# A change to a kernel

A Trainium2 kernel in raw Bass. Each change is traced through the code before it is run; then its result is given, and at the end why.

## The inputs

From the reference program:

~~~python
kernel_name = 'mk_gnn_ffn_d1_gnn_r32_635c2d'
~~~

The reference program's inputs, by name, type and shape:

~~~text
x: float32 [10000, 512]
src: int32 [5000]
dst: int32 [5000]
edge_type_2: int32 [5000]
L0_gnn_basis1: float32 [30, 512, 512]
L0_gnn_att1: float32 [2, 30]
L0_gnn_gate_w1: float32 [2, 512, 1]
L0_gnn_root1: float32 [512, 512]
L0_gnn_bias1: float32 [512]
L0_gnn_basis2: float32 [30, 512, 512]
L0_gnn_att2: float32 [2, 30]
L0_gnn_gate_w2: float32 [2, 512, 1]
L0_gnn_root2: float32 [512, 512]
L0_gnn_bias2: float32 [512]
L0_ffn_gate_w: float32 [8, 512]
L0_ffn_gate_b: float32 [8]
L0_ffn_sw1: float32 [2, 64, 512]
L0_ffn_sb1: float32 [2, 64]
L0_ffn_sw2: float32 [2, 512, 64]
L0_ffn_sb2: float32 [2, 512]
L0_ffn_rw1: float32 [8, 64, 512]
L0_ffn_rb1: float32 [8, 64]
L0_ffn_rw2: float32 [8, 512, 64]
L0_ffn_rb2: float32 [8, 512]
~~~

## The kernel

This version passes the check below. Parts that the changes do not touch are left out, as marked.

~~~python
from contextlib import ExitStack
import concourse.bass as bass
from concourse import mybir
F32 = mybir.dt.float32
F32R = mybir.dt.float32r
I32 = mybir.dt.int32
I16 = mybir.dt.int16
ALU = mybir.AluOpType
ACT = mybir.ActivationFunctionType
AX_X = mybir.AxisListType.X
P = 128
EPS = 1e-5
class Pos:
    def __init__(self, k, i=None, step=0):
        self.k, self.i, self.step = k, i, step
    def __add__(self, n):
        return Pos(self.k + n, self.i, self.step)
    def times(self, a, b=0):
        c = a * self.k + b
        return c if self.i is None else self.i * (a * self.step) + c
    def div(self, n):
        assert self.step % n == 0
        return Pos(self.k // n, self.i, self.step // n)
    def mod(self, n):
        assert self.step % n == 0
        return self.k % n
def wait(eng, sem, value):
    if not isinstance(value, int) or value > 0:
        eng.wait_ge(sem, value)
def gnn_moe_kernel(nc, x, src, dst, etype, basis, att, gate_w, root, bias,
                   moe_gate_wT, moe_gate_b, w1T, sb1, rb1, w2T, sb2, rb2, out):
    N, H = x.shape
    E = src.shape[0]
    KC = H // P
    QT = 4
    NB = basis[0].shape[0]
    R = att[0].shape[0]
    NE = rb1.shape[0]
    FH = w1T.shape[1]
    FC = FH // P
    NT = N // P + 1
    TAIL = N - P
    NG = NT // 2
    assert N % P and NT == 2 * NG + 1 and NT % 8 == 7
    PW = 2 * P
    NPAIR = (E + R * (PW - 1)) // PW
    ET = 2 * NPAIR
    assert NPAIR % 2 == 1
    ER, EC = 125, E // 125
    ISUB = 120 // NB
    BP = NB * ISUB
    BMAIN = BP // 16 * 16
    CS = P // 4
    EARLY = 28
    TURN_AT, REPEATS_AT, W_SPLIT_AT = 34, 42, [68, 64]
    LEADS = {19: -4, 15: -3, 11: -2, 0: -1}
    TRASH = N
    NQ = N // (4 * P) + 1
    QLAST = 3
    LATE, LATE2 = 5, 11
    NA, NC = NT - LATE, NT - LATE2
# ... lines 62 to 64 left out
    SA, SB, SL, SC, SD, SE = "A", "B", "late A", "C", "D", "late C"
    FORMED = [0, 2]
    y1 = nc.dram_tensor("y1", (N + PW, H), F32, kind="Internal").ap()
    z = nc.dram_tensor("z", (N + PW, H), F32, kind="Internal").ap()
    records = nc.dram_tensor("records", (P * ET + P * EC, 2), I32, kind="Internal").ap()
    src_rows = nc.dram_tensor("src_rows", (ET, P), I16, kind="Internal").ap()
    w_dram = [nc.dram_tensor(f"w_dram{l}", (R * ISUB, P, H), F32, kind="Internal").ap() for l in range(2)]
    ctx = ExitStack()
    with ctx:
        base = nc.sbuf_base + (-nc.sbuf_base) % 64
        top = [base]
        def place(name, shape, dt=F32, at=None):
            size = 2 if dt == I16 else 4
            for n in shape[1:]:
                size *= n
            if at is None:
                at = top[0]
                top[0] = at + size + (-size) % 32
            return nc.alloc_sbuf_tensor_at(name, shape, dt, offset=at), at + size + (-size) % 32
        def sb(name, shape, dt=F32):
            return place(name, shape, dt)[0]
# ... lines 86 to 88 left out
        before = sb("before", [P, P])
# ... lines 90 to 216 left out
        bank = [ctx.enter_context(nc.psum_tensor(f"bank{i}", [P, 512], F32)) for i in range(8)]
        tpb, outb, wb, cnt = bank[0:2], bank[2:4], bank[4:6], bank[6]
        downb = [*wb, *tpb]
        def sem(name):
            return ctx.enter_context(nc.semaphore(name))
# ... lines 222 to 279 left out
        s_qag = sem("group_mean_and_variance")
        s_qrs = sem("group_rstd")
        s_rt = sem("router_step")
        s_stw = sem("expert_weights_loaded")
# ... lines 284 to 288 left out
        s_xr = [sem(f"x_loaded{i}") for i in range(2)]
        s_zx = sem("z_plus_x")
        s_qst = sem("group_stats")
        s_qn = sem("group_normalised")
# ... lines 293 to 312 left out
        def wait_apart(eng, sem, value):
            wait(eng, sem, value)
            if not isinstance(value, int):
                eng.sem_inc(s_apart[0 if eng.engine == mybir.EngineType.DVE else 1], 1)
        def phase_of(S):
            for name, t0, t1 in ((SA, 0, NA), (SL, NA, NT), (SC, 0, NC), (SE, NC, NT)):
                if START[name] + t0 <= S < START[name] + t1:
                    return name, S - START[name]
            return None, 0
        START = {SA: A0, SB: B0, SL: L0 - NA, SC: C0, SD: D0, SE: E0 - NC}
        NODES_BEFORE = {SA: 0, SL: 0, SC: NT, SE: NT}
        PAIRS_BEFORE = {SB: 0, SD: NPAIR}
        LAYER = {SA: 0, SB: 0, SL: 0, SC: 1, SD: 1, SE: 1}
        LAST = {SA: NA - 1, SC: NC - 1}
        STORES = [[(n // 2 + 1 - i) // 2 for i in range(2)] for n in (NA, NC)]
        def stored(i, layer):
            return 16 * sum(STORES[l][i] for l in range(layer + 1))
        def buffer_free(i, gg):
            return gg.div(2).times(16, 16 * (STORES[0][i] - (NG + 1) // 2) if gg.k > NG else 0)
        class Step:
            def __init__(self, phase, t):
                self.phase, self.t = phase, t
                self.layer = LAYER[phase]
                self.T = t + START[phase]
                self.n = t + NODES_BEFORE[phase]
                self.g = t.div(2)
                self.gg = t.div(2) + (NG + 1) * self.layer
        class Pair:
            def __init__(self, phase, u):
                self.phase, self.u = phase, u
                self.layer = LAYER[phase]
                self.T = START[phase] + 2 * u
                self.U = PAIRS_BEFORE[phase] + u
                self.e = 2 * self.U
                self.two = 2 * (self.U % 2)
                self.own = 1 - u % 2
        def scattered(eng, layer):
            for j in range(2):
                eng.wait_ge(s_scat[j], 16 * NPAIR * (layer + 1))
        def pair_at(phase, u):
            return Pair(phase, u) if 0 <= u < NPAIR else None
        def later(st, ahead):
            if st.t.i is not None:
                return Step(st.phase, st.t + ahead)
            name, k = phase_of(st.T.k + ahead)
            return Step(name, Pos(k)) if name == st.phase else None
        def lead_in(st):
            left = LAST[st.phase] - st.t.k if st.phase in LAST else -1
            if st.t.i is None and left in LEADS:
                return (SB if st.phase == SA else SD), LEADS[left]
            return None
# ... lines 364 to 373 left out
        LATE_DMAS = (LATE + 1) // 2
        def chunk_end(layer):
            return 2 * (CS - FORMED[layer])
        def w_step(st):
            if st.phase not in LAST or st.t.mod(2) == 0 or (st.t.i is None and st.t.k >= chunk_end(st.layer)):
                return None
            return st.t.div(2) + (FORMED[st.layer] + CS * st.layer)
        def pair_rows(table, g, tiles):
            if tiles == 1:
                return table[TAIL:N, :].rearrange("(p j) d -> p j d", j=1)
            pairs = table[0:2 * P * NG, :].rearrange("(g p j) d -> g p j d", p=P, j=2)
            if g.i is None:
                return pairs[g.k]
            return pairs[bass.ds(g.times(1), 1)].rearrange("g p j d -> p (g j) d")
        late_steps = [Step(SL, Pos(t)) for t in range(NA, NT)]
        late2_steps = [Step(SE, Pos(t)) for t in range(NC, NT)]
        LATE2_PAIRS = range(NC // 2, NG)
        def late2_buffer(g):
            k = (g - NC // 2) % 4
            return (yout[:, k % 2, :, :], k) if k < 2 else ((xn_a, late_out)[k - 2][:, :, :], k)
        def late2_added(eng):
            for k in range(5):
                eng.wait_ge(s_late2[k], 16 * (len(LATE2_PAIRS[k::4]) if k < 4 else 1))
        def is_tail(st):
            return st.t.i is None and st.t.k == NT - 1
        def walk_groups(eng, group):
            for q in range(4):
                group(Pos(q))
            with eng.Fori(1, NQ // 4 - 1) as i:
                for k in range(4):
                    group(Pos(k, i, 4))
            for q in range(NQ - 4, NQ):
                group(Pos(q))
        def tiles_of(q):
            return QLAST if q.i is None and q.k == NQ - 1 else QT
        def missing(q):
            return q.i is None and q.k >= NQ
        block = ctx.enter_context(nc.Block())
        @block.sync
        def _(sp):
            def load_pair(phase, g):
                gg = g + (NG + 1) * LAYER[phase]
                tiles = 1 if g.i is None and g.k == NG else 2
                table = x if phase == SA else y1
                sp.dma_start(xin[:, gg.mod(4), 0:tiles, :], pair_rows(table, g, tiles)).then_inc(s_xin[gg.mod(4)], 16)
            def load_basis(layer, c):
                rows = basis[layer].rearrange("b (s i) o -> (b s) i o", s=ISUB)
                sl = slice(4 * c.k, 4 * c.k + 4) if c.i is None else bass.ds(c.times(4), 4)
                cg = c + CS * layer
                for q in (slice(0, BMAIN), slice(BMAIN, BP)):
                    sp.dma_start(basis_t[q, cg.mod(2), :, :], rows[q, sl, :]).then_inc(s_bin[cg.mod(2)], 16)
# ... lines 425 to 473 left out
            def store_pair(phase, g):
                gg = g + (NG + 1) * LAYER[phase]
                tiles = 1 if g.i is None and g.k == NG else 2
                n = g.times(2, tiles + NODES_BEFORE[phase])
                wait(sp, s_y, n)
                table = y1 if phase == SA else z
                assert tiles == 2
                sp.dma_start(pair_rows(table, g, tiles), yout[:, gg.mod(2), 0:tiles, :]).then_inc(s_ystore[gg.mod(2)], 16)
            def zero_late_rows(layer):
                for table, r in zero_rows[layer]:
                    n = min(P, N + PW - r)
                    sp.dma_start(table[r:r + n, :], zeros[0:n, :]).then_inc(s_zero_rows, 16)
            def flush_stores(phase):
                store_pair(phase, Pos(LAST[phase] // 2))
            def load_experts():
                sp.wait_ge(s_mm, D0)
                sp.dma_start(stage_w1[:], w1T.rearrange("(k p) f -> p k f", p=P)).then_inc(s_stw, 16)
                sp.dma_start(stage_w2[:], w2T.rearrange("(c p) d -> p c d", p=P)).then_inc(s_stw, 16)
# ... lines 492 to 523 left out
            def q_rows(table, q):
                if q.i is None and q.k == NQ - 1:
                    return table[N - QLAST * P:N, :].rearrange("(p j) d -> p j d", j=QLAST)
                groups = table[0:QT * P * (NQ - 1), :].rearrange("(q p j) d -> q p j d", p=P, j=QT)
                if q.i is None:
                    return groups[q.k]
                return groups[bass.ds(q.times(1), 1)].rearrange("q p j d -> p (q j) d")
            def q_tiles(q):
                return QLAST if q.i is None and q.k == NQ - 1 else QT
            def load_group(q):
                if q.i is None and q.k >= NQ:
                    return
                load_z(q)
                load_x(q)
            def load_z(q):
                n = q_tiles(q)
                wait(sp, s_ost[q.mod(4)], q.div(4).times(16))
                sp.dma_start(zr[:, q.mod(4), 0:n, :], q_rows(z, q)).then_inc(s_zin[q.mod(4)], 16)
            def load_x(q):
                n = q_tiles(q)
                wait(sp, s_zx, q.times(1, -1))
                sp.dma_start(xr[:, q.mod(2), 0:n, :], q_rows(x, q)).then_inc(s_xr[q.mod(2)], 16)
            def store_group(q):
                n = q_tiles(q)
                wait(sp, s_oe, q.times(QT, n))
                if n != QT:
                    sp.wait_ge(s_ost[(q.k - 1) % 4], 16 * ((q.k - 1) // 4 + 1))
                sp.dma_start(q_rows(out, q), zr[:, q.mod(4), 0:n, :]).then_inc(s_ost[q.mod(4)], 16)
# ... lines 552 to 563 left out
            def group(q):
                if q.i is not None or q.k > 0:
                    store_group(q + (-1))
                load_group(q + 3)
            walk_groups(sp, group)
            store_group(Pos(NQ - 1))
            for i in range(4):
                sp.wait_ge(s_ost[i], 16 * (NQ // 4))
        @block.gpsimd
        def _(pool):
            pool.memset(ident[:], 0.0).then_inc(s_pool, 1)
            pool.memset(ones[:], 1.0).then_inc(s_pool, 1)
            pool.memset(zeros[:], 0.0).then_inc(s_pool, 1)
            pool.memset(fill_rec[:], 0).then_inc(s_pool, 1)
            pool.iota(e_iota[:], [[1, EC]], base=0, channel_multiplier=EC,
                      allow_small_or_imprecise_dtypes=True).then_inc(s_pool, 1)
            pool.iota(t_iota[:], [[1, NPAIR + 1]], base=0, channel_multiplier=0,
                      allow_small_or_imprecise_dtypes=True).then_inc(s_pool, 1)
            pool.iota(trash_f[:].rearrange("p (u j) -> p u j", j=2), [[0, NPAIR], [P, 2]], base=TRASH, channel_multiplier=1,
                      allow_small_or_imprecise_dtypes=True).then_inc(s_pool, 1)
            pool.memset(lo_row[:], 1.0).then_inc(s_pool, 1)
            pool.memset(minus_half[:], -0.5)
            pool.memset(b2lo[:], 0.0).then_inc(s_pool, 1)
            pool.memset(b2[:], 0.0).then_inc(s_pool, 1)
            pool.wait_ge(s_pool, 10)
            pool.affine_select(out=ident[:], in_=ident[:], compare_op=ALU.not_equal, fill=1.0, base=0,
                               pattern=[[-1, P]], channel_multiplier=1).then_inc(s_pool, 1)
            pool.affine_select(out=lower[:], in_=ones[:], compare_op=ALU.is_gt, fill=0.0, base=0,
                               pattern=[[-1, P]], channel_multiplier=1).then_inc(s_pool, 1)
            pool.affine_select(out=before[:], in_=ones[:], compare_op=ALU.is_gt, fill=0.0, base=0,
                               pattern=[[1, P]], channel_multiplier=-1).then_inc(s_pool, 1)
            pool.iota(fill_rec[:, :, 0].rearrange("p (u j) -> p u j", j=2), [[0, NPAIR], [P, 2]], base=TRASH,
                      channel_multiplier=1).then_inc(s_pool, 1)
            pool.affine_select(out=lo_row[:], in_=lo_row[:], compare_op=ALU.is_ge, fill=0.0, base=-NR2,
                               pattern=[[0, 1]], channel_multiplier=1).then_inc(s_pool, 1)
            pool.wait_ge(s_pool, 15)
            pool.affine_select(out=lo_row[:], in_=lo_row[:], compare_op=ALU.is_ge, fill=0.0, base=2 * NR2 - 1,
                               pattern=[[0, 1]], channel_multiplier=-1).then_inc(s_pool, 1)
            picks = b2lo[:, :].rearrange("p (e f) -> p e f", f=64)
            pool.affine_select(out=picks, in_=picks, compare_op=ALU.not_equal, fill=1.0, base=0,
                               pattern=[[-1, NE], [0, 64]], channel_multiplier=1).then_inc(s_pool, 1)
            pool.wait_ge(s_pool, 17)
            pool.affine_select(out=picks, in_=picks, compare_op=ALU.not_equal, fill=1.0, base=-2 * NR2,
                               pattern=[[-1, NE], [0, 64]], channel_multiplier=1).then_inc(s_pool, 1)
            pool.wait_ge(s_pool, 18)
            pool.tensor_copy(sel[:], picks).then_inc(s_pool, 1)
            pool.memset(e_rec[:], 0).then_inc(s_pool, 1)
            pool.iota(e_pos[:], [[1, EC]], base=P * ET, channel_multiplier=EC).then_inc(s_pool, 1)
            pool.wait_ge(s_pool, 21)
            pool.sem_inc(s_const, 1)
            for l in range(2):
                for r in range(R):
                    pool.dma_start(att_c[:, l, r:r + 1],
                                   att[l][r].rearrange("(b a) -> b a", a=1).to_broadcast([NB, ISUB])
                                   .rearrange("b (s a) -> b s a", a=1)).then_inc(s_recl, 16)
            def rstd_of(r, m, mean, var, key, index, done):
                n = r.shape[-1]
                pool.tensor_scalar(r, var, EPS, None, ALU.add).then_inc(key, 1)
                wait(pool, key, index.times(2, 1))
                pool.tensor_tensor(r, r, minus_half[:, 0:n], ALU.pow).then_inc(key, 1)
                wait_apart(pool, key, index.times(2, 2))
                for i in range(n):
                    ins = pool.tensor_scalar(m[:, i:i + 1], mean[:, i:i + 1], r[:, i:i + 1], -1.0, ALU.mult, ALU.mult)
                ins.then_inc(done, 1)
            def pair_rstd(g):
                s, n = g.mod(4), 1 if g.i is None and g.k == NG else 2
                wait_apart(pool, s_ag, g.times(2, n))
                rstd_of(rstd[:, s, 0:n], nmr[:, s, 0:n], mv[:, s, 0:n, 0], mv[:, s, 0:n, 1], s_rs,
                        g, s_stat)
            for g in range(4):
                pair_rstd(Pos(g))
            pool.wait_ge(s_fill, 16)
            pool.wait_ge(s_pos, 1)
            for g in range(EC // 4):
                pair_rstd(Pos(4 + g))
                for c in range(4 * g, 4 * g + 4):
                    pool.indirect_dma_start(out=records, in_=e_rec[:, c, :], in_offset=None,
                                            out_offset=bass.IndirectOffsetOnAxis(ap=e_pos[:, c:c + 1], axis=0))\
                        .then_inc(s_rec, 16)
            pairs_done = 4 + EC // 4
            pair_rstd(Pos(pairs_done))
            pool.wait_ge(s_rec, 16 * EC)
            rec = fill_rec
            pool.dma_start(rec[:], records[0:P * ET, :].rearrange("(p t) c -> p t c", p=P)).then_inc(s_recl, 16)
            pair_rstd(Pos(pairs_done + 1))
            pool.wait_ge(s_recl, 16 * (2 * R + 1))
            pool.tensor_copy(src_slot[:], rec[:, :, 0]).then_inc(s_slots, 1)
            pool.tensor_copy(dst_slot[:], rec[:, :, 1]).then_inc(s_slots, 1)
            turn_g = TURN_AT // 2 + 3
            for g in range(pairs_done + 2, turn_g):
                pair_rstd(Pos(g))
            pool.wait_ge(s_row16, 1)
            pool.dma_start(src_rows, src_row16[:]).then_inc(s_srow, 16)
            pair_rstd(Pos(turn_g))
            pool.wait_ge(s_srow, 16)
            pool.wait_ge(s_rooth, 2)
            pool.wait_ge(s_rootl, 2)
            pool.dma_start(row_src[:],
                           src_rows.rearrange("(a t) p -> a (t p)", a=1).to_broadcast([P, ET * P])).then_inc(s_srcb, 16)
            def gather(pr):
                for e, t in ((pr.e, 2 * pr.u), (pr.e + 1, 2 * pr.u + 1)):
                    wait(pool, s_xn, e - 5)
                    pool.indirect_dma_start(out=gx[:, e % 6, :], out_offset=None, in_=x if pr.phase == SB else y1,
                                            in_offset=bass.IndirectOffsetOnAxis(ap=dst_slot[:, t:t + 1], axis=0))\
                        .then_inc(s_gx[e % 6], 16)
            def scatter(pr):
                if pr.u == 0:
                    if pr.phase == SB:
                        pool.wait_ge(s_sidx, 1)
                    pool.wait_ge(s_zero_rows, 16 * sum(len(zero_rows[l]) for l in range(pr.layer + 1)))
                    for i in range(2):
                        pool.wait_ge(s_ystore[i], stored(i, pr.layer))
                for j in range(2):
                    wait(pool, s_scat[j], 16 * pr.U)
                for e, t in ((pr.e, 2 * pr.u), (pr.e + 1, 2 * pr.u + 1)):
                    pool.wait_ge(s_msg, e + 1)
                    pool.indirect_dma_start(out=y1 if pr.phase == SB else z,
                                            out_offset=bass.IndirectOffsetOnAxis(ap=scat_slot[:, t:t + 1], axis=0),
                                            in_=msg[:, e % 4, :], in_offset=None, compute_op=ALU.add)\
                        .then_inc(s_scat[e % 2], 16)
            def edge_root(pr):
                r = erstd[:, pr.two:pr.two + 2, 0]
                pool.wait_ge(s_ers, pr.U + 1)
                pool.tensor_tensor(r, r, minus_half[:, 0:2], ALU.pow).then_inc(s_erp, 1)
            def ahead(phase, u):
                a4, a5 = pair_at(phase, u + 4), pair_at(phase, u + 5)
                if a5 and a5.u > 2:
                    gather(a5)
                if phase == SB and a4:
                    edge_root(a4)
            def edges(phase):
                for u in range(NPAIR):
                    if u:
                        scatter(Pair(phase, u - 1))
                    ahead(phase, u)
                scatter(Pair(phase, NPAIR - 1))
            first_g = turn_g + 1
            for left, u in LEADS.items():
                last_g = min(NG, (NA - 1 - left + 3) // 2) if left else NG
                for g in range(first_g, last_g + 1):
                    if u == -4 and g == last_g:
                        for v in range(3):
                            gather(Pair(SB, v))
                    pair_rstd(Pos(g))
                first_g = last_g + 1
                ahead(SB, u)
            edges(SB)
            scattered(pool, 0)
            for g in range(NA // 2, NG):
                pool.wait_ge(s_y, 2 * g + 2)
                pool.dma_start(pair_rows(y1, Pos(g), 2), yout[:, g % 2, :, :], accum_op=ALU.add).then_inc(s_late, 16)
            pool.wait_ge(s_y, NT)
            again = P - N % P
            pool.dma_start(y1[TAIL + again:N, :], xn_e[again:P, 0, :], accum_op=ALU.add).then_inc(s_late, 16)
            pool.wait_ge(s_late, 16 * LATE_DMAS)
            for u in range(3):
                gather(Pair(SD, u))
            for u in range(-4, 0):
                ahead(SD, u)
            edges(SD)
            scattered(pool, 1)
            def add_late2(g):
                rows, k = late2_buffer(g)
                pool.wait_ge(s_y, NT + 2 * g + 2)
                pool.dma_start(pair_rows(z, Pos(g), 2), rows, accum_op=ALU.add).then_inc(s_late2[k], 16)
            def group(q):
                if not missing(q + 3):
                    add_x(q + 3)
                if not missing(q + 2):
                    group_rstd(q + 2)
            def group_rstd(q):
                s, n = q.mod(2), tiles_of(q)
                wait_apart(pool, s_qag, q.times(QT, n))
                rstd_of(qrstd[:, s, 0:n], qnmr[:, s, 0:n], qmv[:, s, 0:n, 0], qmv[:, s, 0:n, 1], s_qrs,
                        q, s_qst)
            def add_x(q):
                n = tiles_of(q)
                wait(pool, s_zin[q.mod(4)], q.div(4).times(16, 16))
                wait(pool, s_xr[q.mod(2)], q.div(2).times(16, 16))
                zq = zr[:, q.mod(4), 0:n, :]
                pool.tensor_tensor(zq, zq, xr[:, q.mod(2), 0:n, :], ALU.add).then_inc(s_zx, 1)
            for g in LATE2_PAIRS[:4]:
                add_late2(g)
            group_rstd(Pos(0))
            add_x(Pos(1))
            for g in LATE2_PAIRS[4:]:
                add_late2(g)
            pool.wait_ge(s_y, 2 * NT)
            pool.dma_start(z[TAIL + again:N, :], scratch[again:P, :], accum_op=ALU.add).then_inc(s_late2[4], 16)
            group_rstd(Pos(1))
            pool.wait_ge(s_cw3, 1)
            add_x(Pos(2))
            walk_groups(pool, group)
        @block.scalar
        def _(act):
            act.wait_ge(s_root[0], 16)
            act.activation(root1h[:], stage0[:], ACT.Copy).then_inc(s_rooth, 1)
            def norm(st):
                par, j = st.gg.mod(4), st.t.mod(2)
                wait(act, s_stat, st.gg.times(1, 1))
                if st.phase == SL and st.t.k < NA + 2:
                    wait(act, s_tp, st.t.k - 1)
                else:
                    wait(act, s_tp, st.T.times(1, -1))
                act.activation(xn_a[:, st.t.mod(2), :], xin[:, par, j, :], ACT.Identity,
                               bias=nmr[:, par, j:j + 1], scale=rstd[:, par, j:j + 1]).then_inc(s_norm, 1)
            def hi(st):
                wait(act, s_tp, st.T.times(1, 1))
                wait(act, s_mm, st.T.times(1, -1))
                s = st.T.mod(2)
                f = ACT.Relu if st.layer else ACT.Copy
                act.activation(th_a[:, s, :], tpb[s][:], f).then_inc(s_hi, 1)
            def edge_hi(pr):
                for b in range(2):
                    wait(act, s_tp, pr.T + b + 1)
                    wait(act, s_mm, pr.T - 2)
                    act.activation(th[pr.own][:, b, :], tpb[(pr.T + b) % 2][:], ACT.Copy).then_inc(s_hi, 1)
            def edge_xn(pr):
                for e in (pr.e, pr.e + 1):
                    s = e % 4
                    wait(act, s_el, e - 3)
                    if pr.phase == SB:
                        wait(act, s_est, pr.U + 1)
                        act.activation(xn_e[:, s, :], gx[:, e % 6, :], ACT.Identity, bias=enmr[:, s, :],
                                       scale=erstd[:, s, :]).then_inc(s_xn, 1)
                    else:
                        wait(act, s_gx[e % 6], 16 * (e // 6 + 1))
                        if pr.u == 0:
                            act.wait_ge(s_late, 16 * LATE_DMAS)
                        act.activation(xn_e[:, s, :], gx[:, e % 6, :], ACT.Relu).then_inc(s_xn, 1)
            def edge_gated(pr):
                s = pr.two
                wait(act, s_gate, pr.e + 2)
                act.activation(gate[:, s:s + 2], logit[:, s:s + 2], ACT.Sigmoid).then_inc(s_sig, 1)
                wait(act, s_sig, pr.U + 1)
                if pr.u:
                    wait(act, s_tp, pr.T)
                for j in range(2):
                    act.activation(eh[:, j, :], xn_e[:, s + j, :], ACT.Copy, scale=gate[:, s + j:s + j + 1]).then_inc(s_eh, 1)
            def message(pr, j):
                e = pr.e + j
                wait(act, s_mm, pr.T + j + 1)
                wait(act, s_scat[j], 16 * (pr.U - 1))
                act.activation(msg[:, e % 4, :], outb[(pr.T + j) % 2][:], ACT.Copy).then_inc(s_msg, 1)
            def w_evac(c):
                u = c.div(2)
                wait(act, s_w, c.times(1, 1))
                if c.mod(2) == 0:
                    wait(act, s_wst[u.mod(2)], u.div(2).times(64))
                act.activation(wevac[:, u.mod(2), c.mod(2), :], wb[c.mod(2)][:], ACT.Copy).then_inc(s_wv, 1)
            def w_hi(layer, m):
                act.wait_ge(s_wl, 32 * (layer + 1))
                act.activation(wrh[:, m, :], wrl[:, m, :].bitcast(F32), ACT.Copy).then_inc(s_wh, 1)
            def expert_hi(n):
                act.wait_ge(s_stw, 32)
                o, i = (w1h, stage_w1) if n < FC else (w2h, stage_w2)
                m = slice(512 * (n % FC), 512 * (n % FC) + 512)
                o, i = (t[:].rearrange("p k f -> p (k f)")[:, m] for t in (o, i))
                act.activation(o, i, ACT.Copy).then_inc(s_ewh, 1)
            def pair_step(phase, u):
                a1, a2, a3 = (pair_at(phase, u + n) for n in (1, 2, 3))
                if u > 0:
                    message(Pair(phase, u - 1), 1)
                if a1:
                    edge_hi(a1)
                if a2:
                    edge_gated(a2)
                if a3:
                    edge_xn(a3)
                if u >= 0:
                    message(Pair(phase, u), 0)
                if phase == SD and u >= NPAIR - 5:
                    expert_hi(u - (NPAIR - 5))
            def step(st):
                a1, a2 = later(st, 1), later(st, 2)
                lead = lead_in(st)
                if a1:
                    hi(a1)
                if a2 and st.phase == SA:
                    norm(a2)
                elif st.phase == SA:
                    norm(Step(SL, st.t + 2))
                c = w_step(st)
                if c is not None:
                    w_evac(c)
                if st.t.i is None:
                    if st.phase == SA and st.t.k == 1:
                        act.wait_ge(s_root[1], 16)
                        act.activation(root2h[:], stage1[:], ACT.Copy).then_inc(s_rooth, 1)
                    if 0 <= st.t.k - W_SPLIT_AT[st.layer] < R * ISUB // 2:
                        for m in range(2):
                            w_hi(st.layer, 2 * (st.t.k - W_SPLIT_AT[st.layer]) + m)
                if lead:
                    pair_step(*lead)
            norm(Step(SA, Pos(0)))
            norm(Step(SA, Pos(1)))
            hi(Step(SA, Pos(0)))
            walk(act, SA, step)
            for u in range(NPAIR):
                pair_step(SB, u)
            hi(late_steps[0])
            message(Pair(SB, NPAIR - 1), 1)
            for st in late_steps:
                if not is_tail(st):
                    hi(Step(SL, st.t + 1))
                if st.t.k + 2 < NT:
                    norm(Step(SL, st.t + 2))
            for c in range(FORMED[1]):
                w_evac(Pos(CS + c))
            hi(Step(SC, Pos(0)))
            walk(act, SC, step)
            for u in range(NPAIR):
                pair_step(SD, u)
            hi(late2_steps[0])
            message(Pair(SD, NPAIR - 1), 1)
            def q_norm(q):
                n = tiles_of(q)
                wait(act, s_qst, q.times(1, 1))
                wait(act, s_qtp, q.times(KC))
                for j in range(n):
                    act.activation(tn[:, j, :], zr[:, q.mod(4), j, :], ACT.Identity,
                                   bias=qnmr[:, q.mod(2), j:j + 1],
                                   scale=qrstd[:, q.mod(2), j:j + 1]).then_inc(s_qn, 1)
            def q_hi(q, k):
                n = tiles_of(q)
                wait(act, s_qtp, q.times(KC, k + 1))
                if k == 0:
                    wait(act, s_dn, q.times(QT, -QT))
                act.activation(tth[:, q.mod(2), k, 0:n * P], tpb[k % 2][:, 0:n * P], ACT.Copy).then_inc(s_qth, 1)
            def gelu(q, c):
                n = tiles_of(q) * P
                u = 5 * q.k + c
                wait(act, s_up, q.times(FC, c + 1))
                wait(act, s_gl, q.times(FC, c - 1))
                act.activation(gel[:, u % 2, 0:n], outb[u % 2][:, 0:n], ACT.Gelu,
                               bias=b1[:, c:c + 1]).then_inc(s_ge, 1)
            def g_hi(q, c):
                n = tiles_of(q) * P
                if c == 0:
                    wait(act, s_ge, q.times(FC, 1))
                    wait(act, s_dn, q.times(QT))
                    source = gel[:, (5 * q.k) % 2, 0:n]
                else:
                    wait(act, s_gs, q.times(NE // 2, c))
                    source = gsc[:, (c - 1) % 2, 0:n]
                act.activation(gth[:, c, 0:n], source, ACT.Copy).then_inc(s_gh, 1)
            def q_exp(q):
                n = tiles_of(q)
                wait(act, s_l2, q.times(1, 1))
                act.activation(ex[:, 0:n, :], lg2[:, 0:n, :], ACT.Exp).then_inc(s_ex, 1)
            def q_logits(q):
                n = tiles_of(q) * P
                wait(act, s_lg, q.times(1, 1))
                act.activation(lgt[:, 0:n], bank[7][:, 0:n], ACT.Copy).then_inc(s_lgt, 1)
            def q_weights(q):
                n = tiles_of(q) * P
                wait(act, s_cwt, q.times(1, 1))
                act.activation(cwt[0:3 * NR2, q.mod(2), 0:n], bank[7][0:3 * NR2, 0:n], ACT.Copy).then_inc(s_ct, 1)
            def group(q):
                nxt = q + 1
                for c in range(FC):
                    begun = q.i is None and q.k == 0 and c < 2
                    if not begun:
                        gelu(q, c)
                    if c == 0 and not begun:
                        g_hi(q, c)
                    if c < KC and not missing(nxt):
                        q_hi(nxt, c)
                    if c:
                        g_hi(q, c)
# ... lines 934 to 958 left out
        def _(pe):
            def product(out_ap, hi_t, lo_t, hi_m, lo_m, ks, start=True, stop=True):
                ks = list(ks)
                for k in ks:
                    for a, b in ((hi_t, hi_m), (lo_t, hi_m), (hi_t, lo_m)):
                        first = start and k == ks[0] and a is hi_t and b is hi_m
                        last = stop and k == ks[-1] and b is lo_m
                        ins = pe.matmul(out_ap, a(k), b(k), start=first, stop=last)
                return ins
            pe.wait_ge(s_const, 1)
            pe.wait_ge(s_cnt, 1)
            pe.matmul(cnt[0:ER, 0:1], before[0:ER, 0:ER], e_scan[:, EC - 1:EC], start=True, stop=True)
            pe.matmul(cnt[:, 1:2], ones[0:ER, :], e_scan[:, EC - 1:EC], start=True, stop=True).then_inc(s_cnt, 1)
            def transpose(st):
                s = st.T.mod(2)
# ... lines 974 to 996 left out
            def multiply(st):
                s = st.T.mod(2)
                wait(pe, s_lo, st.T.times(1, 1))
                if st.phase == SL and st.t.k < NA + 2:
                    pe.wait_ge(s_msg, ET - 1 + st.t.k - NA)
                elif st.phase == SE and st.t.k < NC + 2:
                    pe.wait_ge(s_msg, 2 * ET - 1 + st.t.k - NC)
                else:
# ... lines 1005 to 1011 left out
                def w(t):
                    return lambda k: t[:, bass.ds(r * ISUB + k, 1), :].rearrange("p m o -> p (m o)")
# ... lines 1014 to 1018 left out
                    def turned(t):
                        return lambda k: t[pr.own][:, k // 2, (k % 2) * PW + j * P:(k % 2) * PW + (j + 1) * P]
                    product(outb[(pr.T + j) % 2][:], turned(th), turned(tl), w(wrh), w(wrl), range(KC)).then_inc(s_mm, 1)
            def w_rows(c, layer):
                wait(pe, s_bin[c.mod(2)], c.div(2).times(32, 32))
                wait(pe, s_wv, c.times(1, -1))
                for j in range(4):
                    ins = pe.matmul(wb[c.mod(2)][32 * j:32 * j + 32, :], att_block[layer][:], basis_t[:, c.mod(2), j, :],
                                    start=True, stop=True, tile_position=(0, 32 * j))
                ins.then_inc(s_w, 1)
            def step(st):
# ... lines 1030 to 1044 left out
            def pair_step(phase, u):
                a1 = pair_at(phase, u + 1)
                if a1:
                    edge_turn(a1)
                if u == 0:
                    pe.wait_ge(s_wlo, R * ISUB * (LAYER[phase] + 1))
                edge_multiply(Pair(phase, u))
# ... lines 1052 to 1094 left out
            def spread(q, c):
                n = tiles_of(q) * P
                if c == 1:
                    wait(pe, s_ct, q.times(1, 1))
                wait(pe, s_gs, q.times(NE // 2, c - 1))
                pe.matmul(cnt[:, 0:n], sel[:, 2 * c - 2:2 * c, :].rearrange("p e f -> p (e f)"), cwt[:, q.mod(2), 0:n],
                          start=True, stop=True).then_inc(s_bc, 1)
            def logits(q):
                wait(pe, s_qtl, q.times(KC, KC))
# ... lines 1104 to 1110 left out
            def logits_by_token(q):
                wait(pe, s_lgt, q.times(1, 1))
                for j in range(tiles_of(q)):
                    ins = pe.transpose(bank[7][:, j * P:(j + 1) * P], lgt[:, j * P:(j + 1) * P], ident[:])
                ins.then_inc(s_lgx, 1)
            def transpose_weights(q):
                wait(pe, s_cw3, q.times(1, 1))
                for j in range(tiles_of(q)):
                    ins = pe.transpose(bank[7][0:3 * NR2, j * P:(j + 1) * P],
                                       cw3[:, j, :, :].rearrange("p a b -> p (a b)"), ident[:])
                ins.then_inc(s_cwt, 1)
            def down(q, j):
                wait(pe, s_oe, q.times(QT, j - 3))
                o = downb[j][:]
                pe.matmul(o, cwt[:, q.mod(2), j * P:(j + 1) * P], b2r[:], start=True, stop=False)
                for c in range(FC):
                    if j == 0:
# ... lines 1128 to 1158 left out
        def _(dve):
            chained = [0]
            def link(ins):
                chained[0] += 1
                ins.then_inc(s_chain, 1)
                dve.wait_ge(s_chain, chained[0])
# ... lines 1165 to 1217 left out
            def edge_turned_lo(pr):
                for b in range(2):
                    wait(dve, s_hi, pr.T + b + 1)
                    dve.tensor_tensor(tl[pr.own][:, b, :], tpb[(pr.T + b) % 2][:], th[pr.own][:, b, :].bitcast(F32),
                                      ALU.subtract).then_inc(s_lo, 1)
            def y_out(st):
                wait(dve, s_mm, st.T.times(1, 1))
                apart = is_tail(st)
                if st.phase == SE and st.g.k - 4 in LATE2_PAIRS and not apart:
                    dve.wait_ge(s_late2[0], 16)
                elif st.t.mod(2) == 0 and not apart and (st.phase != SE or late2_buffer(st.g.k)[1] < 2):
                    wait(dve, s_ystore[st.gg.mod(2)], buffer_free(st.gg.mod(2), st.gg))
                if st.t.i is None and st.t.k == 0 and st.phase == SA:
# ... lines 1231 to 1233 left out
                if apart:
                    target = scratch[:] if st.layer else xn_e[:, 0, :]
                elif st.phase == SE:
                    target = late2_buffer(st.g.k)[0][:, st.t.mod(2), :]
                else:
# ... lines 1239 to 1252 left out
            def edge_shift(pr):
                s = slice(pr.two, pr.two + 2)
                dve.wait_ge(s_erp, pr.U + 1)
                dve.scalar_tensor_tensor(out=enmr[:, s, 0], in0=emv[:, s, 0], scalar=-1.0, in1=erstd[:, s, 0],
                                         op0=ALU.mult, op1=ALU.mult).then_inc(s_est, 1)
# ... lines 1258 to 1266 left out
            def edge_lo(pr):
                for j in range(2):
                    s = pr.two + j
                    dve.wait_ge(s_eh, pr.e + j + 1)
                    dve.scalar_tensor_tensor(out=el[:, j, :], in0=xn_e[:, s, :], scalar=gate[:, s:s + 1],
                                             in1=eh[:, j, :].bitcast(F32), op0=ALU.mult, op1=ALU.subtract).then_inc(s_el, 1)
            def edge_same(pr):
                if pr.U > 1:
                    dve.wait_ge(s_tp, pr.T - 2 if pr.u > 1 else (pr.u + 1) * 2 + B0 + ET - 4)
                rows = row_src[:, pr.u * PW:(pr.u + 1) * PW]
                for j in range(2):
                    t = 2 * pr.u + j
                    dve.tensor_scalar(same[:, pr.U % 2, j, :], rows, src_slot[:, t:t + 1], None,
                                      ALU.is_equal).then_inc(s_same, 1)
            def w_lo(layer, m):
                dve.wait_ge(s_wh, R * ISUB * layer + m + 1)
                dve.tensor_tensor(wrl[:, m, :], wrl[:, m, :].bitcast(F32), wrh[:, m, :].bitcast(F32),
                                  ALU.subtract).then_inc(s_wlo, 1)
            def expert_lo(n):
                dve.wait_ge(s_ewh, n + 1)
                o, i, h = (w1l, stage_w1, w1h) if n < FC else (w2l, stage_w2, w2h)
                m = slice(512 * (n % FC), 512 * (n % FC) + 512)
                o, i, h = (t[:].rearrange("p k f -> p (k f)")[:, m] for t in (o, i, h))
                dve.tensor_tensor(o, i, h.bitcast(F32), ALU.subtract).then_inc(s_ewl, 1)
            def find_repeats(first, count):
                for t in range(first, first + count):
                    first_row, masked = (t // 2 * PW, ones_lower[:, 0:PW]) if t % 2 else (t * P, lower[:])
                    n = masked.shape[-1]
                    wait(dve, s_dup, t)
                    dve.scalar_tensor_tensor(out=msg[:, 3, 0:n], in0=row_src[:, first_row:first_row + n],
                                             scalar=src_slot[:, t:t + 1], in1=masked, op0=ALU.is_equal, op1=ALU.mult,
                                             accum_out=dups[:, t:t + 1]).then_inc(s_dup, 1)
            def scatter_rows():
                dve.wait_ge(s_dup, ET)
                link(dve.tensor_scalar(keep[:], dups[:], 0.5, None, ALU.is_lt))
                link(dve.tensor_tensor(dups[:], src_slot[:], trash_f[:], ALU.subtract))
                link(dve.tensor_tensor(dups[:], dups[:], keep[:], ALU.mult))
                dve.tensor_tensor(scat_slot[:], dups[:], trash_f[:], ALU.add).then_inc(s_sidx, 1)
# ... lines 1305 to 1323 left out
            def step(st):
# ... lines 1325 to 1327 left out
                    lo(a1)
                if b1_:
                    y_out(b1_)
                if a4 and st.phase == SA:
                    pair_stats(a4)
                elif st.phase == SA:
                    pair_stats(Step(SL, st.t + 4))
                    if st.t.k + 1 == NA:
                        pair_stats(late_steps[-1])
                if st.t.i is None:
                    if st.phase == SA and st.t.k == 1:
                        dve.wait_ge(s_rooth, 2)
                        dve.tensor_tensor(root2l[:], stage1[:], root2h[:].bitcast(F32), ALU.subtract).then_inc(s_rootl, 1)
                    if st.phase == SA and st.t.k == TURN_AT + 1:
                        dve.wait_ge(s_turned, 1)
                        dve.tensor_copy(src_row16[:], bank[7][0:ET, 0:P]).then_inc(s_row16, 1)
                    if st.phase == SA and st.t.k == REPEATS_AT:
                        dve.wait_ge(s_srcb, 16)
                    if st.phase == SA and REPEATS_AT <= st.t.k < REPEATS_AT + ET // 3:
                        find_repeats(3 * (st.t.k - REPEATS_AT), 3)
                    if st.phase == SA and st.t.k == REPEATS_AT + ET // 3:
                        scatter_rows()
                    if 0 <= st.t.k - W_SPLIT_AT[st.layer] < R * ISUB // 2:
                        for m in range(2):
                            w_lo(st.layer, 2 * (st.t.k - W_SPLIT_AT[st.layer]) + m)
                if lead:
                    pair_step(*lead)
            for t in range(2):
                pair_stats(Step(SA, Pos(t)))
            dve.wait_ge(s_rooth, 1)
            dve.tensor_tensor(root1l[:], stage0[:], root1h[:].bitcast(F32), ALU.subtract).then_inc(s_rootl, 1)
            for t in range(2, 4):
                pair_stats(Step(SA, Pos(t)))
            lo(Step(SA, Pos(0)))
            walk(dve, SA, step)
            for u in range(NPAIR):
                pair_step(SB, u)
            lo(late_steps[0])
            for st in late_steps:
                if not is_tail(st):
                    lo(Step(SL, st.t + 1))
                y_out(st)
            lo(Step(SC, Pos(0)))
            walk(dve, SC, step)
            for u in range(NPAIR):
                pair_step(SD, u)
            def bias_rows():
                dve.wait_ge(s_sm2, 16 * (2 + FC + 6))
                link(dve.tensor_copy(b2r[:], b2[:]))
                link(dve.tensor_tensor(b2lo[:], b2[:], b2r[:].bitcast(F32), ALU.subtract))
                link(dve.tensor_tensor(b2lo[:], b2lo[:], b2r[:].bitcast(F32), ALU.subtract))
                link(dve.scalar_tensor_tensor(out=b2r[:], in0=b2lo[:], scalar=lo_row[:, 0:1], in1=b2r[:].bitcast(F32),
                                              op0=ALU.mult, op1=ALU.add))
            def router_tiles():
                scattered(dve, 1)
                dve.memset(topv[:], -1.0)
                for k in range(KC):
                    dve.tensor_copy(gwp[:, k, :], zeros[:, 0:P])
                for i in range(2):
                    ins = dve.tensor_copy(cwt[:, i, :], zeros[:])
                link(ins)
                link(dve.tensor_copy(gwp[:, :, 0:NE], gw[:]))
                dve.tensor_tensor(gwp[:, :, NE:2 * NE], gw[:], gwp[:, :, 0:NE].bitcast(F32), ALU.subtract)
                dve.memset(cw3[:, :, 0:2, :], 1.0)
                dve.memset(cw3[:, :, 2, :], 0.0).then_inc(s_qs, 1)
                dve.wait_ge(s_qs, 1)
            def q_stats(q, js, done):
                s = q.mod(2)
                for j in js:
                    if j == 0:
                        wait(dve, s_zx, q.times(1, 1))
                    dve.bn_stats(qbn[:, s, j, :], zr[:, q.mod(4), j, :]).then_inc(s_qbn, 1)
                if done:
                    n = tiles_of(q)
                    wait_apart(dve, s_qbn, q.times(QT, n))
                    for j in range(n):
                        dve.bn_aggr(qmv[:, s, j, :], qbn[:, s, j, :]).then_inc(s_qag, 1)
            def q_lo(q, k):
                n, s = tiles_of(q) * P, q.mod(2)
                wait(dve, s_qth, q.times(KC, k + 1))
                dve.tensor_tensor(ttl[:, s, k, 0:n], tpb[k % 2][:, 0:n], tth[:, s, k, 0:n].bitcast(F32),
                                  ALU.subtract).then_inc(s_qtl, 1)
            def weigh(q, c):
                n = tiles_of(q) * P
                wait(dve, s_ge, q.times(FC, c + 1))
                wait(dve, s_bc, q.times(NE // 2, c))
                dve.tensor_tensor(gsc[:, (c - 1) % 2, 0:n], gel[:, (5 * q.k + c) % 2, 0:n], cnt[:, 0:n],
                                  ALU.mult).then_inc(s_gs, 1)
            def g_lo(q, c):
                n = tiles_of(q) * P
                wait(dve, s_gh, q.times(FC, c + 1))
                source = gel[:, (5 * q.k) % 2, 0:n] if c == 0 else gsc[:, (c - 1) % 2, 0:n]
                dve.tensor_tensor(gtl[:, c, 0:n], source, gth[:, c, 0:n].bitcast(F32), ALU.subtract).then_inc(s_gl, 1)
            def steps(q, total):
                done = [0]
                def chain(ins, last=False):
                    done[0] += 1
                    ins.then_inc(s_rt, 1)
                    wait_apart(dve, s_rt, q.times(total, done[0]))
                return chain, done
            ROUTER = 14
            def route_a(q, chain):
                n = tiles_of(q)
                wait(dve, s_lgx, q.times(1, 1))
                parts = bank[7][:, 0:n * P].rearrange("p (j k e) -> p j e k", k=P // NE, e=NE)[:, :, :, 0:2]
                chain(dve.tensor_reduce(lgs[:, 0:n, :], parts, AX_X, ALU.add))
                chain(dve.tensor_tensor(lg[:, 0:n, :], lgs[:, 0:n, :],
                                        gbias[:].rearrange("p (a e) -> p a e", a=1).to_broadcast([P, n, NE]), ALU.add))
                chain(dve.tensor_reduce(mx[:, 0:n], lg[:, 0:n, :], AX_X, ALU.max))
                wait(dve, s_ex, q.times(1))
                dve.tensor_tensor(lg2[:, 0:n, :], lg[:, 0:n, :],
                                  mx[:, 0:n].rearrange("p (j a) -> p j a", a=1).to_broadcast([P, n, NE]),
                                  ALU.subtract).then_inc(s_l2, 1)
            def route_b(q, chain):
                n = tiles_of(q)
                wait(dve, s_ex, q.times(1, 1))
                chain(dve.tensor_reduce(sm[:, 0:n], ex[:, 0:n, :], AX_X, ALU.add))
                chain(dve.reciprocal(rc[:, 0:n], sm[:, 0:n]))
                chain(dve.tensor_tensor(pr[:, 0:n, :], ex[:, 0:n, :],
                                        rc[:, 0:n].rearrange("p (j a) -> p j a", a=1).to_broadcast([P, n, NE]), ALU.mult))
                for j in range(n):
                    ins = dve.max(mx8[:, j, :], pr[:, j, :])
                chain(ins)
                chain(dve.tensor_copy(topv[:, 0:n, 0:2], mx8[:, 0:n, 0:2]))
                for j in range(n):
                    ins = dve.match_replace(rest[:, j, :], topv[:, j, :], pr[:, j, :], 0.0)
                chain(ins)
                chain(dve.tensor_tensor(cw[:, 0:n, :], pr[:, 0:n, :], rest[:, 0:n, :], ALU.subtract))
                chain(dve.tensor_copy(cwh[:, 0:n, :], cw[:, 0:n, :]))
                wait(dve, s_cwt, q.times(1))
                chain(dve.tensor_copy(cw3[:, 0:n, 0, 0:NE], cwh[:, 0:n, :].bitcast(F32)))
                chain(dve.tensor_copy(cw3[:, 0:n, 1, 0:NE], cwh[:, 0:n, :].bitcast(F32)))
                chain(dve.tensor_tensor(cw3[:, 0:n, 2, 0:NE], cw[:, 0:n, :], cwh[:, 0:n, :].bitcast(F32), ALU.subtract))
                dve.sem_inc(s_cw3, 1)
            def q_out(q, j):
                wait(dve, s_dn, q.times(QT, j + 1))
                zt = zr[:, q.mod(4), j, :]
                dve.tensor_tensor(zt, downb[j][:], zt, ALU.add).then_inc(s_oe, 1)
            def group(q):
                nxt, nn = q + 1, q + 2
                for c in range(FC):
                    if c:
                        weigh(q, c)
                    else:
                        g_lo(q, c)
                    if c < KC and not missing(nxt):
                        q_lo(nxt, c)
                    if c:
                        g_lo(q, c)
                    if not missing(nn) and c < tiles_of(nn):
                        q_stats(nn, [c], c == tiles_of(nn) - 1)
                chain, _ = steps(nxt, ROUTER)
                if not missing(nxt):
                    route_a(nxt, chain)
                q_out(q, 0)
                if not missing(nxt):
                    route_b(nxt, chain)
                for j in range(1, tiles_of(q)):
                    q_out(q, j)
            def add_first():
                dve.wait_ge(s_xr[0], 16)
                dve.wait_ge(s_zin[0], 16)
                for j in range(QT):
                    ins = dve.tensor_tensor(zr[:, 0, j, :], zr[:, 0, j, :], xr[:, 0, j, :], ALU.add)
                ins.then_inc(s_zx, 1)
            lo(late2_steps[0])
            for i, st in enumerate(late2_steps):
                if not is_tail(st):
                    lo(Step(SE, st.t + 1))
                y_out(st)
                if i < FC:
                    expert_lo(FC + i)
                elif i == FC:
                    bias_rows()
                elif i == FC + 1:
                    router_tiles()
                elif i == FC + 2:
                    add_first()
                elif i == FC + 3:
                    q_stats(Pos(0), range(QT), True)
            for k in range(KC):
                q_lo(Pos(0), k)
            chain, _ = steps(Pos(0), ROUTER)
            route_a(Pos(0), chain)
            q_stats(Pos(1), range(QT), True)
            route_b(Pos(0), chain)
            late2_added(dve)
            walk_groups(dve, group)
def kernel(**inputs):
    import numpy as _np
    import concourse.bacc as _bacc
    from concourse import mybir as _mybir
    from concourse.bass_utils import run_bass_kernel_spmd as _run
    nc = _bacc.Bacc("TRN2", target_bir_lowering=False, num_devices=1)
    f = {k.replace("L0_", ""): _np.asarray(v) for k, v in inputs.items()}
    laid = {k: f[k] for k in ("x", "src", "dst", "edge_type_2", "gnn_basis1", "gnn_basis2", "gnn_att1", "gnn_att2",
                              "gnn_gate_w1", "gnn_gate_w2", "gnn_root1", "gnn_root2", "gnn_bias1", "gnn_bias2",
                              "ffn_gate_b", "ffn_sb1", "ffn_rb1", "ffn_sb2", "ffn_rb2")}
    d = f["x"].shape[1]
    laid["gate_wT"] = f["ffn_gate_w"].T
    laid["w1T"] = _np.concatenate([f["ffn_sw1"].reshape(-1, d), f["ffn_rw1"].reshape(-1, d)]).T
    laid["w2T"] = _np.concatenate([f["ffn_sw2"].transpose(0, 2, 1).reshape(-1, d),
                                   f["ffn_rw2"].transpose(0, 2, 1).reshape(-1, d)])
    arrays, ap = {}, {}
    for name, a in laid.items():
        a = _np.ascontiguousarray(a)
        arrays["in_" + name] = a
        ap[name] = nc.dram_tensor("in_" + name, a.shape, _mybir.dt.from_np(a.dtype), kind="ExternalInput").ap()
    out = nc.dram_tensor("out", f["x"].shape, _mybir.dt.from_np(f["x"].dtype), kind="ExternalOutput").ap()
    gnn_moe_kernel(nc, ap["x"], ap["src"], ap["dst"], ap["edge_type_2"], [ap["gnn_basis1"], ap["gnn_basis2"]],
                   [ap["gnn_att1"], ap["gnn_att2"]], [ap["gnn_gate_w1"], ap["gnn_gate_w2"]],
                   [ap["gnn_root1"], ap["gnn_root2"]], [ap["gnn_bias1"], ap["gnn_bias2"]],
                   ap["gate_wT"], ap["ffn_gate_b"], ap["w1T"], ap["ffn_sb1"], ap["ffn_rb1"], ap["w2T"],
                   ap["ffn_sb2"], ap["ffn_rb2"], out)
    r = _run(nc, [arrays], core_ids=[0])
    return r.results[0]["out"]
~~~

## The check

Each version is built for the chip and then run in the instruction-level simulator with its race detector on. The run must end, and the outputs must be finite and agree with the reference within bounds. A version can fail by a data race, a semaphore race, a deadlock, NaN or inf, wrong values, a read of memory that it has not written, or a refusal by the build. The simulator fills memory that was never written with NaN and refuses most reads of bytes that still belong to an earlier tile.

## Change 1, to the kernel above

~~~diff
--- before.py
+++ after.py
@@ -742,15 +742,16 @@
                 wait(pool, s_xr[q.mod(2)], q.div(2).times(16, 16))
                 zq = zr[:, q.mod(4), 0:n, :]
                 pool.tensor_tensor(zq, zq, xr[:, q.mod(2), 0:n, :], ALU.add).then_inc(s_zx, 1)
-            for g in LATE2_PAIRS[:4]:
+            for g in LATE2_PAIRS[:3]:
                 add_late2(g)
-            group_rstd(Pos(0))
             add_x(Pos(1))
-            for g in LATE2_PAIRS[4:]:
+            for g in LATE2_PAIRS[3:]:
                 add_late2(g)
+                if g == LATE2_PAIRS[3]:
+                    group_rstd(Pos(0))
+            group_rstd(Pos(1))
             pool.wait_ge(s_y, 2 * NT)
             pool.dma_start(z[TAIL + again:N, :], scratch[again:P, :], accum_op=ALU.add).then_inc(s_late2[4], 16)
-            group_rstd(Pos(1))
             pool.wait_ge(s_cw3, 1)
             add_x(Pos(2))
             walk_groups(pool, group)
@@ -1505,11 +1506,12 @@
                     add_first()
                 elif i == FC + 3:
                     q_stats(Pos(0), range(QT), True)
+                elif i == FC + 4:
+                    q_stats(Pos(1), range(QT), True)
             for k in range(KC):
                 q_lo(Pos(0), k)
             chain, _ = steps(Pos(0), ROUTER)
             route_a(Pos(0), chain)
-            q_stats(Pos(1), range(QT), True)
             route_b(Pos(0), chain)
             late2_added(dve)
             walk_groups(dve, group)
~~~

### Trace

1. The diff by hunks.
 - Pool tail: `add_late2` runs for three pairs instead of four before `add_x(Pos(1))`. `group_rstd(Pos(0))` moves from before `add_x(Pos(1))` to after the fourth late pair. `group_rstd(Pos(1))` moves ahead of the tail DMA. Touched, among others: `s_late2`, `s_y`, `s_zx`, `s_qag`, `s_qrs`, `s_qst`, `zr[:, 1]`, `xr[:, 1]`, `qrstd`, `qnmr`.
 - Vector tail: `q_stats(Pos(1), ...)` moves from after `route_a(Pos(0))` to `i == FC + 4`. Touched: `s_zx`, `s_qbn`, `s_qag`, `qbn[:, 1]`, `qmv[:, 1]`, `zr[:, 1]`.

2. Sizes. `NT == 2 * NG + 1` and `NC = NT - 11`, so `NC // 2 = NG - 5` and `LATE2_PAIRS` holds five pairs. `late2_steps` holds i = 0..10: i = 0,1 is pair 0, up to i = 8,9 for pair 4, with i = 10 the tail. `gelu` uses `5 * q.k + c`, which fits FC = 5. Then `add_first` runs at i = 7, `q_stats(Pos(0))` at i = 8 and the new call at i = 9. Index 9 exists, so the statistics of group 1 are not lost.

3. Does the new order deadlock? Pool: pairs 0, 1, 2 wait for `s_y` up to the `y_out` of i = 5. `add_x(Pos(1))` waits for `s_zin[1]` and `s_xr[1]` at 16. Pair 3 waits for i = 7. `group_rstd(Pos(0))` waits `s_qag` >= 4, given by Vector at i = 8. Vector's `y_out` at i = 8 waits `s_late2[0]` >= 16, from pair 0, already issued. Pair 4 waits for i = 9, whose `y_out` precedes `q_stats(Pos(1))`. That call waits `s_zx` >= 2, from `add_first` and `add_x(Pos(1))`, neither of which depends on it. `group_rstd(Pos(1))` waits `s_qag` >= 8, given at i = 9. The tail DMA waits for i = 10, which Vector reaches unaided by it. `load_x(Pos(1))` waits `s_zx` >= 0, which is no wait. No cycle shows in the printed lines; the startup loads lie among lines left out.

4. Are the moved statistics sound by themselves? `q_stats(Pos(1))` uses slot 1 of `qbn` and `qmv`, while group 0 uses slot 0. `wait_apart(dve, s_qbn, ...)` at 8 covers all eight `bn_stats`. Only Vector increments `s_qbn` and `s_qag`. `group_rstd(Pos(1))` writes slot 1 of `qrstd` after group 0's work. This part closes.

5. Who increments `s_zx`? Vector does once, in `add_first`: `ins.then_inc(s_zx, 1)`. Pool does in every `add_x`. Two engines share the count, so what orders the first two increments? Formerly `group_rstd(Pos(0))` stood before `add_x(Pos(1))`; its wait on `s_qag` >= 4 needed `q_stats(Pos(0))`, which itself followed the wait on `s_zx` >= 1 from `add_first`. So Vector's increment made 1 and Pool's made 2.

6. What orders them now? Before `add_x(Pos(1))`, Pool's latest Vector wait is pair 2's `pool.wait_ge(s_y, NT + 2 * g + 2)`, met at i = 5. `add_first` is issued at i = 7, after `router_tiles` at i = 6. The other waits are on the loads `s_zin[1]` and `s_xr[1]`, which do not depend on `add_first`. Could load order save it? Group 0's loads being earlier would not show that Vector has finished its four adds, and the Trainium skill's DMA page says completion is not FIFO per issuing engine. So Pool's increment may bring `s_zx` to 1 first.

7. Who waits for the value 1? Two places.
 - `q_stats(Pos(0))` does `wait(dve, s_zx, 1)` and then reads `zr[:, 0, j, :]`. If Pool's increment meets it, the last `add_first` output may be unfinished; the Trainium skill's Vector engine page says the DRAIN does not make a same-engine read-after-write safe.
 - `load_x(Pos(2))` has `wait(sp, s_zx, q.times(1, -1))`, value 1, then overwrites `xr[:, 0]`. `add_first` reads `xr[:, 0]`. With Pool's increment counted, the load may overwrite those rows while or before Vector reads them.

8. Is there another line that guards `xr[:, 0]`? `load_x` has no other wait. `load_group(q + 3)` starts at group 3, so group 2 is loaded in the startup code left out, through a form not printed; the `q_stats` wait alone still shows the ambiguity. Later waits at 2 or more need both initial increments, so those close.

9. `late2_added(dve)` still waits for all five late semaphores, and the tail add's wait `s_y` >= 2 * NT is intact. Moving `group_rstd(Pos(1))` ahead of the tail DMA only delays that DMA.

10. Forecast: the fault is that the wait `s_zx` >= 1 can be met by either Vector's or Pool's increment, on any schedule unordered. The damage behind it is a data race on `zr[:, 0]`, and on `xr[:, 0]` if group 2 is loaded through `load_x`. The ambiguous count is the root and is met at the wait itself, so a semaphore race ranks first, a data race second. Deadlock and wrong values rank far below.

Verdict before the run: it fails with a semaphore race (chance of passing: 6 in 100).

### Result

The version failed with a data race.

~~~text
RaceCondition: Single-core race (core 0)
READ(xr_134) without proper synchronization with prior op WRITE(xr_134) that updates x_loaded0 to 32, but this READ only waited on x_loaded0 >= 16. The prior op is SDMA packets on HWDGE queue of SP (qSPDynamicHW) engines 0,1,2,3,4,5,6,7,8,9,10,11,12,13,14,15 (#463 on engine 0).
Prior Instruction I-1043 :  SP DMACopy wait:S[z_plus_x]>=1 out=[dt.float32@xr_134_set:[[4096, 128], [1, 2048]]] in=[dt.float32@in_x_set+524288:[[2048, 128], [1, 2048]]] queue=qSPDynamicHW mode=Copy oob_is_err=True cce_op=AluOpType.bypass single_packet=False ant_dge_precooked=True  update:S[x_loaded0]+=16
Current Instruction I-17118 : DVE TensorTensor wait:S[z_loaded0]>=16 out=[dt.float32@zr_137_set:[[8192, 128], [1, 512]]] in=[dt.float32@zr_137_set:[[8192, 128], [1, 512]], dt.float32@xr_134_set:[[4096, 128], [1, 512]]] op=AluOpType.add 
~~~

## Trying a fix

Steps 6 and 7 found this: I-1043, meeting `z_plus_x` >= 1, refills `xr` and raises `x_loaded0` to 32 while I-17118 in `add_first` waited only for 16 there. Pool must wait for `add_first` before `add_x(Pos(1))`; that single place protects every wait for 1.

~~~diff
--- before.py
+++ after.py
@@ -745,4 +745,5 @@
             for g in LATE2_PAIRS[:3]:
                 add_late2(g)
+            pool.wait_ge(s_zx, 1)
             add_x(Pos(1))
             for g in LATE2_PAIRS[3:]:
~~~

The first increment of `s_zx` can now come only from `add_first`, and Pool's follows it, so both waits for 1 are unambiguous. Vector reaches i = 7 with only pairs 0 to 2 issued, and its i = 8 needs pair 0 alone, so no cycle appears. The new order of pair 3 and the earlier `q_stats(Pos(1))` remain; a clash with memory or semaphores in left-out lines is the remaining risk. Chance of passing: 85 in 100.

The patched version passed the check.

The pass confirms that this one wait suffices: it cures the fault, and both the new Pool order and the earlier `q_stats(Pos(1))` stay. What it gives up is `add_x(Pos(1))` running ahead of `add_first`, whose increment of `s_zx` there was the fault; pair 3, issued behind it, now also waits for `add_first`. The left-out lines brought no second failure in this run, and the patched version was not run on a chip.

## Why change 1 failed

A wait for at least a count names no engine. On a semaphore that two engines increment, an increment that the wait did not mean to count is safe when it is ordered after the wait, or after the increments that the wait counted. Before the change, `wait_apart(pool, s_qag, ...)` at 4 supplied that order: it needed `q_stats(Pos(0))`, which follows `add_first`.

A chip would be exposed too: the Trainium skill's overview says that engines are independent and that unsynced access to the same memory is a real hazard.

The trace in hindsight. Steps 5 to 7 reached the cause; step 10 ranked it wrongly. It rightly called the ambiguous count "the root", but put the data race second, assuming without a check that the checker names the count before the memory conflict. Step 7 had already written the reported pair.

Step 8 left that pair conditional, because the call that loads group 2 lies among the lines left out. I-1043 settles it: it waits for `z_plus_x` >= 1 and writes `xr` from its start, as the printed `load_x` does for group 2, where `s_zx` alone guards the reuse of a slot.

Step 7's other place, `wait(dve, s_zx, q.times(1, 1))` in `q_stats(Pos(0))`, could be met by Pool's increment too. The message does not name it, and the patched version closes it with the same added wait. The counts in step 2 hold.

To carry over. When a move leaves a second engine's increment of a shared semaphore ordered neither after a wait nor after the increments that the wait counted, follow what the wait releases: if that is an access that conflicts with one not yet finished, such as the overwrite by `load_x` here, expect a data race on that buffer.
